# A change to a kernel

A Trainium2 kernel in Tile for eight cores. Each change is traced through the code before it is run; then its result is given, and at the end why.

## The inputs

From the reference program:

~~~python
kernel_name = 'mk_recurrent_d1_jaxref_r4_c27aff'
~~~

The reference program's inputs, by name, type and shape, before any split over the cores:

~~~text
L0_attn_hidden_states: bfloat16 [2, 2048, 1024]
L0_attn_w_qkv: bfloat16 [1536, 1024]
L0_attn_b_qkv: bfloat16 [1536]
L0_attn_w_dense: bfloat16 [1024, 1024]
L0_attn_b_dense: bfloat16 [1024]
L0_ffn_W: bfloat16 [1024, 1024]
L0_ffn_b: bfloat16 [1024]
L0_ffn_A: bfloat16 [1024, 32]
L0_ffn_Bmat: bfloat16 [32, 1024]
L0_ffn_LiMEs: bfloat16 [8, 32]
~~~

## The kernel

This version passes the check below. Lines that stand in the diff are not repeated here, as marked.

~~~python
import numpy as np
import ml_dtypes
import concourse.tile as tile
import concourse.bass as bass
from concourse import mybir
A = mybir.AluOpType
F = mybir.ActivationFunctionType
BF = mybir.dt.bfloat16
F32 = mybir.dt.float32
PSUM = bass.MemoryType.PSUM
X = mybir.AxisListType.X
GROUPS = [list(range(8))]
S = 2048
CH = 256
def input_shard_spec():
    return {
        "L0_attn_w_qkv": (("core_b", "hbm"), None),
        "L0_attn_b_qkv": (("core_b", "hbm"),),
    }
def _consts():
    d = np.arange(0, 32, 2, dtype=np.float32) / 32
    inv = 1.0 / (np.float32(1000000.0) ** d)
    fr = np.outer(np.arange(S, dtype=np.float32), inv)
    emb = np.concatenate([fr, fr], -1).T
    cos = np.tile(np.cos(emb), (4, 1))
    sin = np.tile(np.sin(emb), (4, 1))
    eye = np.eye(128, dtype=np.float32)
    rot32 = np.zeros((32, 32), np.float32)
    for m in range(32):
        if m < 16:
            rot32[m + 16, m] = -1.0
        else:
            rot32[m - 16, m] = 1.0
    rot = np.kron(np.eye(4, dtype=np.float32), rot32)
    reps = []
    for g in range(2):
        r = np.zeros((128, 128), np.float32)
        p = np.zeros((128, 128), np.float32)
# ... lines 39 to 47 stand in the diff
    segs.append((q0, 0, 128, 0, True))
    segs.append((q0, 128, 128, 0, False))
    segs.append((q0 + 1, 128, 128, 0, True))
    lo = max(0, 2 * c - 6)
    for j in range(lo, 2 * c):
        segs.append((j, 0, 256, 0, False))
    if c >= 4:
        j = 2 * c - 7
        segs.append((j, 0, 128, 0, False))
        segs.append((j, 128, 128 if c in (5, 7) else 64, 64, False))
        segs.append((j - 1, 0, 64, 64, False))
        if c >= 6:
            segs.append((3, 0, 256, 64, False))
    return segs
def _slots(c):
    slots, cur, used = [], [], 0
    for kt, q, n, p0, tri in _segments(c):
        while n:
            take = min(n, 512 - used)
            cur.append((kt, q, take, p0, tri, used))
            used += take
            q += take
            n -= take
            if used == 512:
                slots.append((cur, used))
                cur, used = [], 0
# ... lines 74 to 79 stand in the diff
    wqkv, bqkv = ins["L0_attn_w_qkv"], ins["L0_attn_b_qkv"]
    wd, bd = ins["L0_attn_w_dense"], ins["L0_attn_b_dense"]
    W, b, Am, Bm, Li = (ins["L0_ffn_" + k] for k in ("W", "b", "A", "Bmat", "LiMEs"))
    out = outs[0]
    mats_np, cs_np = _consts()
    mats_d = nc.inline_tensor(mats_np, name="mats_c")
# ... lines 86 to 225 stand in the diff
        LiT = P1.tile([32, 8], BF, name="LiT")
        LiS = P1.tile([8, 32], BF, name="LiS")
        Baug = P1.tile([33, 1024], BF, name="Baug")
        bdr = P1.tile([1, 1024], BF, name="bdr")
# ... lines 230 to 259 stand in the diff
                    nc.tensor.matmul(ph[:, 0:8], lhsT=xa[:, k, 128 * u : 128 * u + 128, 1], rhs=AW[:, k, 32:40], start=(k == 0), stop=False)
# ... lines 261 to 278 stand in the diff
            nc.vector.tensor_reduce(m2[:], pm[:], axis=X, op=A.max)
            nc.vector.tensor_scalar(m2[:], m2[:], 1e-6, None, op0=A.max)
            r2 = P1.tile([2, 1], F32, name="r2")
# ... lines 282 to 289 stand in the diff
            nc.vector.tensor_copy(sc2[:], pb[:])
            lg = P1.tile([128, 2, 8], F32, name="lg")
            nc.vector.tensor_scalar(lg[:], hs[:, :, 0, :], sc2[:, 0:1], None, op0=A.mult)
            nc.vector.scalar_tensor_tensor(lg[:], hs[:, :, 1, :], sc2[:, 1:2], lg[:], op0=A.mult, op1=A.add)
            m8 = P1.tile([128, 2, 8], F32, name="m8")
# ... lines 295 to 300 stand in the diff
            nc.vector.tensor_tensor(lg[:], lg[:], sm[:].to_broadcast([128, 2, 8]), op=A.mult)
            for u in range(2):
# ... lines 303 to 308 stand in the diff
            nc.vector.tensor_tensor(mk[:], mk[:], lg[:], op=A.mult)
            nc.vector.tensor_reduce(sm[:], mk[:], axis=X, op=A.add)
            nc.vector.tensor_scalar(sm[:], sm[:], 1e-9, None, op0=A.add)
# ... lines 312 to 390 stand in the diff
~~~

## The check

Each version is built for the chip and then run in the instruction-level simulator with its race detector on. The run must end, and the outputs must be finite and agree with the reference within bounds. A version can fail by a data race, a semaphore race, a deadlock, NaN or inf, wrong values, a read of memory that it has not written, or a refusal by the build. The simulator fills memory that was never written with NaN and refuses most reads of bytes that still belong to an earlier tile. Tile gives a tile its slot at its first write; tiles of one tag take their slots in the order in which the code first writes them, while other ready work may be reordered; a deadlock over slots is found when the kernel is built.

## Change 1, to the kernel above

~~~diff
--- before.py
+++ after.py
@@ -39,9 +39,11 @@
         r[32 * g : 32 * g + 32] = np.tile(np.eye(32, dtype=np.float32), (1, 4))
         p[32 * g : 32 * g + 32] = np.tile(rot32, (1, 4))
         reps += [r, p]
-    mats = np.concatenate([eye, rot] + reps, 1)
+    neg = np.zeros((128, 33), np.float32)
+    neg[:, [0, 1, 32]] = -1.0
+    mats = np.concatenate([eye, rot] + reps + [neg], 1)
     bf = ml_dtypes.bfloat16
-    return mats.astype(bf), np.concatenate([cos, sin], 1).astype(bf)
+    return mats.astype(bf), np.stack([cos, sin], 1).astype(bf)
 def _segments(c):
     segs = []
     q0 = 2 * c
@@ -74,6 +76,32 @@
     if cur:
         slots.append((cur, used))
     return slots
+class _Fill:
+    def __init__(self):
+        self.q = []
+        self.now = 0
+    def add(self, gen, ready=0):
+        e = [gen, ready]
+        self.q.append(e)
+        return e
+    def _step(self, e):
+        r = next(e[0], None)
+        if r is None:
+            self.q.remove(e)
+            return 0.0
+        if isinstance(r, tuple):
+            e[1] = self.now + r[1]
+            return 0.0
+        return r
+    def pull(self, budget):
+        while budget > 0:
+            e = next((e for e in self.q if e[1] <= self.now), None)
+            if e is None:
+                return
+            budget -= self._step(e)
+    def drain(self, e):
+        while e in self.q:
+            self._step(e)
 def kernel(tc, ins, outs):
     nc = tc.nc
     x = ins["L0_attn_hidden_states"]
@@ -86,140 +114,29 @@
     cs_d = nc.inline_tensor(cs_np, name="cossin_c")
     pid = nc.sync.partition_id()
     bq_i = pid // 4
+    ET = mybir.EngineType
     from contextlib import ExitStack
     with ExitStack() as st:
         P1 = st.enter_context(tc.tile_pool(name="p1", bufs=1))
         P2 = st.enter_context(tc.tile_pool(name="p2", bufs=2))
         P3 = st.enter_context(tc.tile_pool(name="p3", bufs=3))
         PP = st.enter_context(tc.tile_pool(name="pp", bufs=6))
+        PS = st.enter_context(tc.tile_pool(name="psnd", bufs=5))
         ps_s = st.enter_context(tc.tile_pool(name="ps_s", bufs=2, space=PSUM))
         ps_c = st.enter_context(tc.tile_pool(name="ps_c", bufs=2, space=PSUM))
         ps_m = st.enter_context(tc.tile_pool(name="ps_m", bufs=2, space=PSUM))
-        mats = P1.tile([128, 768], BF, name="mats")
-        nc.scalar.dma_start(mats[:], mats_d[:, :])
+        st.enter_context(tc.manual_schedule(engines={ET.PE, ET.Activation, ET.SP}))
+        mats = P1.tile([128, 801], BF, name="mats")
         eye, rot = mats[:, 0:128], mats[:, 128:256]
         rep = [(mats[:, 256 + 256 * g : 384 + 256 * g], mats[:, 384 + 256 * g : 512 + 256 * g]) for g in range(2)]
+        neg = mats[:, 768:801]
         wqT = P1.tile([128, 8, 384], BF, name="wqT")
-        nc.sync.dma_start_transpose(wqT[:], wqkv[:, :])
-        cs = P1.tile([128, 2 * S], BF, name="cs")
-        nc.scalar.dma_start(cs[:], cs_d[:, :])
-        bq = P1.tile([128, 2], F32, name="bq")
-        bkv = P1.tile([128, 1], F32, name="bkv")
-        bq_b = P1.tile([128, 2], BF, name="bq_b")
-        bkv_b = P1.tile([128, 1], BF, name="bkv_b")
-        for g in range(2):
-            o = g * 192
-            nc.scalar.dma_start(bq_b[:, g : g + 1], bqkv[o : o + 128].unsqueeze(1))
-            nc.scalar.dma_start(bkv_b[32 * g : 32 * g + 32, :], bqkv[o + 128 : o + 160].unsqueeze(1))
-            nc.scalar.dma_start(bkv_b[64 + 32 * g : 96 + 32 * g, :], bqkv[o + 160 : o + 192].unsqueeze(1))
-        nc.gpsimd.tensor_copy(bq[:], bq_b[:])
-        nc.gpsimd.tensor_copy(bkv[:], bkv_b[:])
         wkv = P1.tile([128, 8, 4, 32], BF, name="wkv")
-        wv4 = wqT[:].rearrange("p k (g c) -> p k g c", g=2)
-        nc.gpsimd.tensor_copy(wkv[:, :, 0:2, :], wv4[:, :, :, 128:160])
-        nc.gpsimd.tensor_copy(wkv[:, :, 2:4, :], wv4[:, :, :, 160:192])
-        ones = P1.tile([128, 128], BF, name="ones")
-        nc.gpsimd.memset(ones[:], 1.0)
-        mhalf = P1.tile([128, 4], F32, name="mhalf")
-        nc.gpsimd.memset(mhalf[:], -0.5)
+        wrow = P1.tile([33, 384], BF, name="wrow")
         QT = [P1.tile([128, S], BF, name=f"QT{g}") for g in range(2)]
         KT = [P1.tile([128, S], BF, name=f"KT{g}") for g in range(2)]
         V = P1.tile([128, 16, 64], BF, name="V")
         xoT = P1.tile([128, 8, 512], BF, name="xoT")
-        def layernorm(xt, n, dst):
-            stt = P3.tile([128, 2, 2, 6], F32, name="stt", tag="stt")
-            mv = P3.tile([128, 2, 2], F32, name="mv", tag="mv")
-            rs = P3.tile([128, 2, 1], F32, name="rs", tag="rs")
-            for i in range(n):
-                for k in range(2):
-                    nc.vector.bn_stats(stt[:, i, k, :], xt[:, i, 512 * k : 512 * k + 512])
-                nc.vector.bn_aggr(mv[:, i, :], stt[:, i, :, :])
-            nc.gpsimd.tensor_scalar(rs[:, 0:n, :], mv[:, 0:n, 1:2], 1e-5, None, op0=A.add)
-            nc.gpsimd.tensor_tensor(rs[:, 0:n, :], rs[:, 0:n, :], mhalf[:, 0:n].unsqueeze(2), op=A.pow)
-            for i in range(n):
-                xn = P3.tile([128, 1024], BF, name="xn", tag="xn")
-                nc.vector.tensor_scalar(xn[:], xt[:, i, :], mv[:, i, 0:1], rs[:, i, :], op0=A.subtract, op1=A.mult)
-                nc.sync.dma_start_transpose(dst[:, :, 128 * i : 128 * i + 128], xn[:])
-        def prep(t):
-            xnT = P2.tile([128, 8, 512], BF, name="xnT", tag="xnT")
-            for u in range(2):
-                r0 = 512 * t + 256 * u
-                xt = P3.tile([128, 2, 1024], BF, name="xt", tag="xt")
-                nc.sync.dma_start(xt[:], x[bass.ds(bq_i, 1), r0 : r0 + 256, :].rearrange("o (n p) d -> p (o n) d", p=128))
-                layernorm(xt, 2, xnT[:, :, 256 * u : 256 * u + 256])
-            tok = slice(512 * t, 512 * t + 512)
-            cos, sin = cs[:, 512 * t : 512 * t + 512], cs[:, S + 512 * t : S + 512 * t + 512]
-            pk = ps_m.tile([128, 512], F32, name="pk", tag="m")
-            for k in range(8):
-                nc.tensor.matmul(pk[:], lhsT=wkv[:, k, :, :].rearrange("p a c -> p (a c)"), rhs=xnT[:, k, :], start=(k == 0), stop=(k == 7))
-            tk = P2.tile([64, 2, 512], BF, name="tk", tag="tk")
-            vT = P2.tile([128, 512], BF, name="vT", tag="vT")
-            nc.vector.scalar_tensor_tensor(tk[:, 0, :], pk[0:64, :], bkv[0:64, :], cos[0:64, :], op0=A.add, op1=A.mult)
-            nc.vector.scalar_tensor_tensor(tk[:, 1, :], pk[0:64, :], bkv[0:64, :], sin[0:64, :], op0=A.add, op1=A.mult)
-            nc.vector.tensor_scalar(vT[64:128, :], pk[64:128, :], bkv[64:128, :], None, op0=A.add)
-            for g in range(2):
-                pr = ps_m.tile([128, 512], F32, name="pr", tag="m")
-                nc.tensor.matmul(pr[:], lhsT=rep[g][0][0:64, :], rhs=tk[:, 0, :], start=True, stop=False)
-                nc.tensor.matmul(pr[:], lhsT=rep[g][1][0:64, :], rhs=tk[:, 1, :], start=False, stop=True)
-                nc.scalar.copy(KT[g][:, tok], pr[:])
-            pv = ps_m.tile([128, 4, 64], BF, name="pv", tag="m")
-            for i in range(4):
-                nc.tensor.transpose(pv[:, i, :], vT[64:128, 128 * i : 128 * i + 128], eye[64:128, 64:128])
-            nc.vector.tensor_copy(V[:, 4 * t : 4 * t + 4, :], pv[:])
-            for g in range(2):
-                pq = ps_m.tile([128, 512], F32, name="pq", tag="m")
-                for k in range(8):
-                    nc.tensor.matmul(pq[:], lhsT=wqT[:, k, 192 * g : 192 * g + 128], rhs=xnT[:, k, :], start=(k == 0), stop=(k == 7))
-                tq = P2.tile([128, 2, 512], BF, name="tq", tag="tq")
-                nc.vector.scalar_tensor_tensor(tq[:, 0, :], pq[:], bq[:, g : g + 1], cos, op0=A.add, op1=A.mult)
-                nc.vector.scalar_tensor_tensor(tq[:, 1, :], pq[:], bq[:, g : g + 1], sin, op0=A.add, op1=A.mult)
-                p2 = ps_m.tile([128, 512], F32, name="p2", tag="m")
-                nc.tensor.matmul(p2[:], lhsT=eye, rhs=tq[:, 0, :], start=True, stop=False)
-                nc.tensor.matmul(p2[:], lhsT=rot, rhs=tq[:, 1, :], start=False, stop=True)
-                nc.vector.tensor_copy(QT[g][:, tok], p2[:])
-        rall = P1.tile([128, 16, 8], F32, name="rall")
-        def attention(c, g, dst):
-            cd = ps_c.tile([128, 512], F32, name="cd", tag="cd")
-            slots = _slots(c)
-            for si, (pieces, w) in enumerate(slots):
-                Ps = []
-                for hp in range(2):
-                    sc = ps_s.tile([128, 2, 512], F32, name="sc", tag="sc")
-                    for kt, q, n, p0, tri, col in pieces:
-                        for hh in range(2):
-                            h = 2 * hp + hh
-                            r = slice(32 * h, 32 * h + 32)
-                            nc.tensor.matmul(sc[:, hh, col : col + n], lhsT=KT[g][r, 128 * kt : 128 * kt + 128],
-                                             rhs=QT[g][r, CH * c + q : CH * c + q + n], start=True, stop=True, tile_position=(32 * h, 0))
-                    P = PP.tile([128, 2, 512], BF, name="P", tag="P")
-                    nc.scalar.activation(P[:, :, 0:w], sc[:, :, 0:w], F.Exp, scale=1.0 / 32)
-                    for kt, q, n, p0, tri, col in pieces:
-                        if tri:
-                            nc.gpsimd.affine_select(P[:, :, col : col + n], P[:, :, col : col + n], [[0, 2], [1, n]], A.is_ge, 0.0, base=0, channel_multiplier=-1)
-                    Ps.append(P)
-                for pi, (kt, q, n, p0, tri, col) in enumerate(pieces):
-                    first = si == 0 and pi == 0
-                    last = si == len(slots) - 1 and pi == len(pieces) - 1
-                    for which in range(2):
-                        for h in range(4):
-                            lhsT = V[p0:128, kt, 32 * g : 32 * g + 32] if which == 0 else ones[p0:128, 0:32]
-                            nc.tensor.matmul(cd[32 * h : 32 * h + 32, 256 * which + q : 256 * which + q + n], lhsT=lhsT,
-                                             rhs=Ps[h // 2][p0:128, h % 2, col : col + n], start=(first and which == 0), stop=(last and which == 1),
-                                             tile_position=(p0, 32 * h), skip_group_check=True)
-            T = P2.tile([128, 256], F32, name="T", tag="T")
-            R = rall[:, 2 * c + g, :]
-            RT = P2.tile([128, 256], F32, name="RT", tag="RT")
-            nc.vector.transpose(T[:], cd[:, 256:512])
-            nc.vector.reciprocal(R, T[:].rearrange("p (b j) -> p b j", j=32)[:, :, 0])
-            nc.vector.transpose(RT[:].rearrange("p (b j) -> p b j", j=32), R.unsqueeze(2).to_broadcast([128, 8, 32]))
-            nc.vector.tensor_tensor(dst, cd[:, 0:256].rearrange("p (s t) -> p s t", t=64), RT[:].rearrange("p (s t) -> p s t", t=64), op=A.mult)
-        xo = P1.tile([128, 4, 1024], BF, name="xo")
-        def own_ln():
-            for i in range(4):
-                for bb in range(2):
-                    nc.sync.dma_start(xo[64 * bb : 64 * bb + 64, i, :], x[bb, bass.ds(pid * 64 + 512 * i, 64), :])
-            for u in range(2):
-                layernorm(xo[:, 2 * u : 2 * u + 2, :], 2, xoT[:, :, 256 * u : 256 * u + 256])
         WT = P1.tile([128, 8, 1024], BF, name="WT")
         wdT = P1.tile([128, 8, 1024], BF, name="wdT")
         AW = P1.tile([128, 8, 40], BF, name="AW")
@@ -230,30 +147,200 @@
         b8 = P1.tile([1, 8], BF, name="b8")
         zpT = P1.tile([33, 512], BF, name="zpT")
         zT = P1.tile([32, 512], BF, name="zT")
-        u_t = P1.tile([128, 4, 1024], BF, name="u_t")
-        def weights():
-            nc.sync.dma_start_transpose(WT[:], W[:, :])
-            nc.sync.dma_start_transpose(wdT[:], wd[:, :])
-            nc.scalar.dma_start(AW[:, :, 0:32], Am[:, :].rearrange("(k p) r -> p k r", p=128))
+        u_t = P1.tile([128, 8, 512], BF, name="u_t")
+        xres = P1.tile([128, 8, 512], BF, name="xres")
+        xo = {}
+        ones = P1.tile([128, 128], BF, name="ones")
+        mhalf = P1.tile([128, 4], F32, name="mhalf")
+        rall = P1.tile([128, 16, 8], F32, name="rall")
+        mxs = P1.tile([128, 8, 2], F32, name="mxs")
+        UNITS = [(0, 256), (256, 256), (512, 512), (1024, 512), (1536, 512)]
+        nu = len(UNITS)
+        stb = [P1.tile([128, n // 128, 33], BF, name=f"stb{i}") for i, (r, n) in enumerate(UNITS)]
+        cst = {}
+        xt = {}
+        def load_x(u):
+            r0, n = UNITS[u]
+            xt[u] = []
+            for r in range(r0, r0 + n, 256):
+                t_ = P3.tile([128, 2, 1024], BF, name="xt", tag="xt")
+                nc.sync.dma_start(t_[:], x[bass.ds(bq_i, 1), r : r + 256, :].rearrange("o (n p) d -> p (o n) d", p=128))
+                xt[u] += [t_[:, 0, :], t_[:, 1, :]]
+        xTs = {}
+        def load_xT(u):
+            r0, n = UNITS[u]
+            xTs[u] = P3.tile([128, 8, 512], BF, name="xT", tag="xT")[:, :, 0:n]
+            nc.sync.dma_start_transpose(xTs[u], x[bass.ds(bq_i, 1), r0 : r0 + n, :].rearrange("o t d -> (o t) d"))
+        def load_cs(u, eng):
+            r0, n = UNITS[u]
+            cst[u] = P3.tile([128, 2, 512], BF, name="cst", tag="cst")[:, :, 0:n]
+            eng.dma_start(cst[u], cs_d[:, :, r0 : r0 + n])
+        load_x(0)
+        nc.sync.dma_start_transpose(wqT[:], wqkv[:, :])
+        nc.scalar.dma_start(mats[:], mats_d[:, :])
+        load_xT(0)
+        load_cs(0, nc.scalar)
+        bq2 = bqkv[:].rearrange("(o g c) -> o g c", o=1, g=2)
+        nc.gpsimd.memset(wrow[:], 0.0)
+        nc.scalar.dma_start(wrow[2:3, 0:256].rearrange("p (g c) -> p g c", g=2), bq2[:, :, 0:128])
+        nc.scalar.dma_start(wrow[2:3, 256:384].rearrange("p (a g c) -> p a g c", a=2, g=2)[:, 0], bq2[:, :, 128:160])
+        nc.scalar.dma_start(wrow[2:3, 256:384].rearrange("p (a g c) -> p a g c", a=2, g=2)[:, 1], bq2[:, :, 160:192])
+        load_x(1)
+        load_xT(1)
+        load_cs(1, nc.sync)
+        load_x(2)
+        load_xT(2)
+        load_cs(2, nc.sync)
+        for s_ in stb:
+            nc.gpsimd.memset(s_[:], 0.0)
+        nc.gpsimd.memset(ones[:], 1.0)
+        nc.gpsimd.memset(mhalf[:], -0.5)
+        nc.gpsimd.memset(zpT[32:33, :], 1.0)
+        wv4 = wqT[:].rearrange("p k (g c) -> p k g c", g=2)
+        nc.vector.tensor_copy(wkv[:, :, 0:2, :], wv4[:, :, :, 128:160])
+        nc.vector.tensor_copy(wkv[:, :, 2:4, :], wv4[:, :, :, 160:192])
+        psum = ps_m.tile([128, 512], F32, name="pws", tag="m")
+        for k in range(8):
+            nc.tensor.matmul(psum[0:33, 0:256], lhsT=neg, rhs=wv4[:, k, :, 0:128], start=(k == 0), stop=False, skip_group_check=True)
+        for k in range(8):
+            nc.tensor.matmul(psum[0:33, 256:384], lhsT=neg, rhs=wkv[:, k, :, :].rearrange("p a c -> p (a c)"), start=False, stop=(k == 7), skip_group_check=True)
+        whi = P1.tile([33, 384], BF, name="whi")
+        nc.scalar.copy(wrow[0:2, :], psum[0:2, 0:384])
+        nc.scalar.copy(whi[32:33, :], psum[32:33, 0:384])
+        nc.vector.tensor_tensor(wrow[32:33, :], psum[32:33, 0:384], whi[32:33, :], op=A.subtract)
+        rstd = [P1.tile([128, n // 128], F32, name=f"rs{i}") for i, (r, n) in enumerate(UNITS)]
+        rsb = [P1.tile([128, n // 128], BF, name=f"rsb{i}") for i, (r, n) in enumerate(UNITS)]
+        def ln_stats(src, mv):
+            stt = P3.tile([128, 2, 6], F32, name="stt", tag="stt")
+            for k in range(2):
+                nc.vector.bn_stats(stt[:, k, :], src[:, 512 * k : 512 * k + 512])
+            nc.vector.bn_aggr(mv, stt[:])
+        def stats(u):
+            nt = UNITS[u][1] // 128
+            E = nc.vector if u == 0 else nc.gpsimd
+            mv = P3.tile([128, 4, 2], F32, name="mv", tag="mv")
+            ve = P3.tile([128, 4], F32, name="ve", tag="ve")
+            for i in range(nt):
+                ln_stats(xt[u][i], mv[:, i, :])
+                yield 0.3
+            s_, v = stb[u], ve[:, 0:nt]
+            E.tensor_scalar(v, mv[:, 0:nt, 1], 1e-5, None, op0=A.add)
+            nc.gpsimd.tensor_tensor(rstd[u][:], v, mhalf[:, 0:nt], op=A.pow)
+            E.tensor_copy(s_[:, :, 0], mv[:, 0:nt, 0])
+            E.tensor_copy(s_[:, :, 32], mv[:, 0:nt, 0])
+            E.tensor_tensor(s_[:, :, 1], mv[:, 0:nt, 0], s_[:, :, 0], op=A.subtract)
+            E.tensor_copy(rsb[u][:], rstd[u][:])
+            E.tensor_tensor(s_[:, :, 2], v, rstd[u][:], op=A.mult)
+        def prep(u):
+            r0, n = UNITS[u]
+            nt = n // 128
+            tok = slice(r0, r0 + n)
+            first = u == 0
+            fsm = n / 2400.0
+            pt = ps_m.tile([128, 2, 512], BF, name="pt", tag="m")
+            for i in range(nt):
+                nc.tensor.transpose(pt[0:33, 0, 128 * i : 128 * i + 128], stb[u][:, i, :], eye)
+                nc.tensor.transpose(pt[:, 1, 128 * i : 128 * i + 128], rsb[u][:, i : i + 1].to_broadcast([128, 128]), eye)
+            yield 0.06 * nt * 2
+            rows = P2.tile([33, 512], BF, name="rows", tag="rows")
+            rB = P2.tile([128, 512], BF, name="rB", tag="rB")
+            crs = P2.tile([128, 2, 512], BF, name="crs", tag="crs")
+            (nc.scalar.copy if first else nc.vector.tensor_copy)(rows[:, 0:n], pt[0:33, 0, 0:n])
+            nc.vector.tensor_copy(rB[:, 0:n], pt[:, 1, 0:n])
+            E = nc.vector if u < 2 else nc.gpsimd
+            for a in range(2):
+                E.tensor_tensor(crs[:, a, 0:n], cst[u][:, a, :], rB[:, 0:n], op=A.mult)
+            cos, sin = crs[:, 0, 0:n], crs[:, 1, 0:n]
+            pk = ps_m.tile([128, 512], F32, name="pk", tag="m")[:, 0:n]
+            for k in range(8):
+                nc.tensor.matmul(pk, lhsT=wkv[:, k, :, :].rearrange("p a c -> p (a c)"), rhs=xTs[u][:, k, :], start=(k == 0), stop=False)
+                yield fsm
+            nc.tensor.matmul(pk, lhsT=wrow[:, 256:384], rhs=rows[:, 0:n], start=False, stop=True)
+            yield fsm
+            tk = P2.tile([64, 2, 512], BF, name="tk", tag="tk")
+            vT = P1.tile([128, 512], BF, name="vT", tag="vT")
+            nc.vector.tensor_tensor(tk[:, 0, 0:n], pk[0:64, :], cos[0:64, :], op=A.mult)
+            nc.vector.tensor_tensor(tk[:, 1, 0:n], pk[0:64, :], sin[0:64, :], op=A.mult)
+            (nc.scalar.copy if first else nc.vector.tensor_copy)(vT[64:128, 0:n], pk[64:128, :])
+            pqs = {}
+            def q_proj(g):
+                pq = ps_m.tile([128, 512], F32, name="pq", tag="m")[:, 0:n]
+                for k in range(8):
+                    nc.tensor.matmul(pq, lhsT=wqT[:, k, 192 * g : 192 * g + 128], rhs=xTs[u][:, k, :], start=(k == 0), stop=False)
+                    yield fsm
+                nc.tensor.matmul(pq, lhsT=wrow[:, 128 * g : 128 * g + 128], rhs=rows[:, 0:n], start=False, stop=True)
+                yield fsm
+                tq = P2.tile([128, 2, 512], BF, name="tq", tag="tq")
+                nc.vector.tensor_tensor(tq[:, 1, 0:n], pq, sin, op=A.mult)
+                nc.vector.tensor_tensor(tq[:, 0, 0:n], pq, cos, op=A.mult)
+                pqs[g] = tq
+            def k_rep(g):
+                pr = ps_m.tile([128, 512], F32, name="pr", tag="m")[:, 0:n]
+                nc.tensor.matmul(pr, lhsT=rep[g][0][0:64, :], rhs=tk[:, 0, 0:n], start=True, stop=False)
+                nc.tensor.matmul(pr, lhsT=rep[g][1][0:64, :], rhs=tk[:, 1, 0:n], start=False, stop=True)
+                (nc.scalar.copy if first else nc.vector.tensor_copy)(KT[g][:, tok], pr)
+                return 2 * fsm
+            def q_rot(g):
+                p2 = ps_m.tile([128, 512], F32, name="p2", tag="m")[:, 0:n]
+                nc.tensor.matmul(p2, lhsT=rot, rhs=pqs[g][:, 1, 0:n], start=True, stop=True)
+                nc.vector.tensor_tensor(QT[g][:, tok], p2, pqs[g][:, 0, 0:n], op=A.add)
+                return fsm
+            def v_tr():
+                pv = ps_m.tile([128, 4, 64], BF, name="pv", tag="m")
+                for i in range(nt):
+                    nc.tensor.transpose(pv[:, i, :], vT[64:128, 128 * i : 128 * i + 128], eye[64:128, 64:128])
+                nc.vector.tensor_tensor(V[:, r0 // 128 : r0 // 128 + nt, :], pv[:, 0:nt, :], rstd[u][:].unsqueeze(2).to_broadcast([128, nt, 64]), op=A.mult)
+                return 0.05 * nt
+            yield from q_proj(0)
+            yield k_rep(0)
+            yield q_rot(0)
+            yield from q_proj(1)
+            yield k_rep(1)
+            yield q_rot(1)
+            yield v_tr()
+        def own_ln(i):
+            mv = P3.tile([128, 4, 2], F32, name="mv", tag="mv")
+            rs = P3.tile([128, 1], F32, name="rso", tag="rso")
+            ln_stats(xo[i], mv[:, 0, :])
+            nc.gpsimd.tensor_scalar(rs[:], mv[:, 0, 1:2], 1e-5, None, op0=A.add)
+            nc.gpsimd.tensor_tensor(rs[:], rs[:], mhalf[:, 0:1], op=A.pow)
+            xn = P2.tile([128, 1024], BF, name="xn", tag="xn")
+            nc.vector.tensor_scalar(xn[:], xo[i][:], mv[:, 0, 0:1], rs[:], op0=A.subtract, op1=A.mult)
+            nc.sync.dma_start_transpose(xoT[:, :, 128 * i : 128 * i + 128], xn[:])
+        def load_own():
+            for bb in range(2):
+                for h in range(2):
+                    src = x[bb, 1024 * h : 1024 * h + 1024, :].rearrange("(c s t) d -> s c t d", s=8, t=32)[bass.ds(pid, 1)]
+                    xo[2 * bb + h] = P2.tile([128, 1024], BF, name="xo", tag="xo")
+                    nc.sync.dma_start(xo[2 * bb + h][:], src.rearrange("s c t d -> (s c) t d"))
+        def load_res():
+            for bb in range(2):
+                for o in range(2):
+                    j = 32 * (2 * bb + o)
+                    src = x[bb, :, 512 * o : 512 * o + 512].rearrange("(c s t) d -> s t c d", s=8, t=32)[bass.ds(pid, 1)]
+                    nc.sync.dma_start(xres[j : j + 32, :, :], src.rearrange("s t c d -> (s t) c d"))
+        def load_small():
+            nc.sync.dma_start(AW[:, :, 0:32], Am[:, :].rearrange("(k p) r -> p k r", p=128))
+            nc.sync.dma_start(LiS[:], Li[:, :])
+            nc.sync.dma_start(Baug[0:32, :], Bm[:, :])
+            nc.sync.dma_start(Baug[32:33, :], b[:].unsqueeze(0))
+            nc.sync.dma_start(bdr[:], bd[:].unsqueeze(0))
+            nc.sync.dma_start(b8[:], b[0:8].unsqueeze(0))
+            nc.gpsimd.tensor_scalar(Baug[0:32, :], Baug[0:32, :], 0.5, None, op0=A.mult)
+        def router():
             nc.gpsimd.tensor_copy(AW[:, :, 32:40], WT[:, :, 0:8])
-            nc.scalar.dma_start(LiS[:], Li[:, :])
-            nc.scalar.dma_start(Baug[0:32, :], Bm[:, :])
-            nc.scalar.dma_start(Baug[32:33, :], b[:].unsqueeze(0))
-            nc.gpsimd.tensor_scalar(Baug[0:32, :], Baug[0:32, :], 0.5, None, op0=A.mult)
-            nc.scalar.dma_start(bdr[:], bd[:].unsqueeze(0))
-            nc.scalar.dma_start(b8[:], b[0:8].unsqueeze(0))
-            nc.gpsimd.memset(zpT[32:33, :], 1.0)
             pl = ps_m.tile([32, 8], BF, name="pl", tag="m")
             nc.tensor.transpose(pl[:], LiS[:], eye[0:8, 0:8])
             nc.vector.tensor_copy(LiT[:], pl[:])
-        def router():
             pz = ps_m.tile([32, 512], F32, name="pz", tag="m")
             for k in range(8):
                 nc.tensor.matmul(pz[:], lhsT=AW[:, k, 0:32], rhs=xoT[:, k, :], start=(k == 0), stop=(k == 7))
+                yield 0.22
             nc.vector.tensor_copy(zT[:], pz[:])
             xa = xoT[:].rearrange("p k (a two) -> p k a two", two=2)
             za = zT[:].rearrange("p (a two) -> p a two", two=2)
             hs = P1.tile([128, 2, 2, 8], F32, name="hs")
+            yield ("wait", 1)
             for u in range(2):
                 ph = ps_m.tile([128, 16], F32, name="ph", tag="m")
                 for k in range(8):
@@ -261,18 +348,21 @@
                 nc.tensor.matmul(ph[:, 0:8], lhsT=ones[0:1, :], rhs=b8[:], start=False, stop=True)
                 nc.tensor.matmul(ph[:, 8:16], lhsT=za[:, 128 * u : 128 * u + 128, 1], rhs=LiT[:], start=True, stop=True)
                 nc.vector.tensor_copy(hs[:, u, :, :].rearrange("p a e -> p (a e)"), ph[:])
+                yield 0.4
             mx = P1.tile([128, 2], F32, name="mx")
             for a in range(2):
                 nc.vector.tensor_reduce(mx[:, a : a + 1], hs[:, :, a, :], axis=mybir.AxisListType.XY, op=A.max, apply_absolute_value=True)
-            mxs = P1.tile([128, 8, 2], F32, name="mxs")
             with tc.collective(replica_groups=GROUPS, shared_outs=[mxs[:]], sems=1) as cc:
                 (recv,) = cc.sems
                 n = cc.remote_dma_broadcast_einops(mxs[:], mx[:], remote_sem=recv, repeat="R p f -> S p R f")
                 cc.wait_inc(recv, n, acquire=[mxs[:]])
+            yield ("wait", 4)
             mg = P1.tile([128, 2], F32, name="mg")
             nc.vector.tensor_reduce(mg[:], mxs[:].rearrange("p r a -> p a r"), axis=X, op=A.max)
             eyef = P1.tile([128, 128], F32, name="eyef")
             nc.gpsimd.tensor_copy(eyef[:], eye)
+            onef = P1.tile([2, 128], F32, name="onef")
+            nc.gpsimd.memset(onef[:], 1.0)
             pm = ps_m.tile([2, 128], F32, name="pm", tag="m")
             nc.tensor.transpose(pm[:], mg[:], eyef[:])
             m2 = P1.tile([2, 1], F32, name="m2")
@@ -282,8 +372,7 @@
             nc.vector.reciprocal(r2[:], m2[:])
             dg = P1.tile([2, 2], F32, name="dg")
             nc.vector.tensor_scalar(dg[:], eyef[0:2, 0:2], r2[:], 0.5, op0=A.mult, op1=A.mult)
-            onef = P1.tile([2, 128], F32, name="onef")
-            nc.gpsimd.memset(onef[:], 1.0)
+            yield ("wait", 1)
             pb = ps_m.tile([128, 2], F32, name="pb", tag="m")
             nc.tensor.matmul(pb[:], lhsT=onef[:], rhs=dg[:], start=True, stop=True)
             sc2 = P1.tile([128, 2], F32, name="sc2")
@@ -295,6 +384,7 @@
             sm = P1.tile([128, 2, 1], F32, name="sm")
             nc.vector.tensor_reduce(sm[:], lg[:], axis=X, op=A.max)
             nc.vector.tensor_tensor(lg[:], lg[:], sm[:].to_broadcast([128, 2, 8]), op=A.subtract)
+            yield ("wait", 1)
             nc.scalar.activation(lg[:], lg[:], F.Exp)
             nc.vector.tensor_reduce(sm[:], lg[:], axis=X, op=A.add)
             nc.vector.reciprocal(sm[:], sm[:])
@@ -303,6 +393,7 @@
                 nc.vector.max(m8[:, u, :], lg[:, u, :])
             mk = P1.tile([128, 2, 8], F32, name="mk")
             nc.vector.tensor_tensor(mk[:], lg[:], m8[:, :, 1:2].to_broadcast([128, 2, 8]), op=A.subtract)
+            yield ("wait", 1)
             nc.scalar.activation(mk[:], mk[:], F.Exp, scale=-2.0)
             nc.vector.tensor_scalar(mk[:], mk[:], 1.0, None, op0=A.add)
             nc.vector.reciprocal(mk[:], mk[:])
@@ -312,79 +403,188 @@
             nc.vector.reciprocal(sm[:], sm[:])
             wb = P1.tile([128, 2, 8], BF, name="wb")
             nc.vector.tensor_tensor(wb[:], mk[:], sm[:].to_broadcast([128, 2, 8]), op=A.mult)
+            yield ("wait", 1)
             pw = ps_m.tile([8, 2, 128], BF, name="pw", tag="m")
             for u in range(2):
                 nc.tensor.transpose(pw[:, u, :], wb[:, u, :], eye)
             wT = P1.tile([8, 256], BF, name="wT")
             nc.vector.tensor_copy(wT[:], pw[:].rearrange("p u a -> p (u a)"))
+            yield ("wait", 1)
             pp = ps_m.tile([32, 256], F32, name="pp", tag="m")
             nc.tensor.matmul(pp[:], lhsT=LiS[:], rhs=wT[:], start=True, stop=True)
             nc.vector.tensor_tensor(zpT[0:32, :].rearrange("p (a two) -> p a two", two=2), za,
                                     pp[:].unsqueeze(2).to_broadcast([32, 256, 2]), op=A.mult)
-        def gate(i):
-            for o in range(2):
-                pg = ps_m.tile([128, 512], F32, name="pg", tag="m")
-                oc = slice(512 * o, 512 * o + 512)
-                for k in range(8):
-                    nc.tensor.matmul(pg[:], lhsT=xoT[:, k, 128 * i : 128 * i + 128], rhs=WT[:, k, oc], start=(k == 0), stop=False)
-                nc.tensor.matmul(pg[:], lhsT=zpT[:, 128 * i : 128 * i + 128], rhs=Baug[:, oc], start=False, stop=True)
-                th = P2.tile([128, 512], F32, name="th", tag="th")
-                nc.scalar.activation(th[:], pg[:], F.Tanh, scale=0.5)
-                nc.vector.scalar_tensor_tensor(u_t[:, i, oc], th[:], 1.0, pg[:], op0=A.add, op1=A.mult)
-        sends = {}
-        def finish(i):
-            snd = sends[i]
-            rcv = P2.tile([128, 8, 2, 64], BF, name="rcv", tag="rcv")
+            yield ("wait", 1)
+        TILES4 = [(bb, o, 32 * (2 * bb + o), slice(512 * o, 512 * o + 512)) for bb in range(2) for o in range(2)]
+        def gate(c):
+            pg = ps_m.tile([128, 512], F32, name="pg", tag="m")
+            for k in range(9):
+                for bb, o, j, oc in TILES4:
+                    tk_ = slice(256 * bb + 32 * c, 256 * bb + 32 * c + 32)
+                    lhsT, rhs = (xoT[:, k, tk_], WT[:, k, oc]) if k < 8 else (zpT[:, tk_], Baug[:, oc])
+                    nc.tensor.matmul(pg[j : j + 32, :], lhsT=lhsT, rhs=rhs, start=(k == 0), stop=(k == 8), tile_position=(0, j), skip_group_check=True)
+                yield 0.22
+            th = P2.tile([128, 512], F32, name="th", tag="th")
+            yield ("wait", 1)
+            nc.scalar.activation(th[:], pg[:], F.Tanh, scale=0.5)
+            nc.vector.scalar_tensor_tensor(u_t[:, c, :], th[:], 1.0, pg[:], op0=A.add, op1=A.mult)
+        sends, recvs = {}, {}
+        def exchange(c):
+            snd = sends[c]
+            rcv = P2.tile([128, 8, 2, 32], BF, name="rcv", tag="rcv")
             with tc.collective(replica_groups=GROUPS, shared_outs=[rcv[:]], sems=1) as cc:
                 (recv,) = cc.sems
                 n = cc.remote_dma_broadcast_einops(rcv[:].rearrange("p r g t -> p r (g t)"), snd[:].rearrange("p s g t -> p (s g t)"),
                                                    remote_sem=recv, rearrange="R p (S c) -> S p R c")
                 cc.wait_inc(recv, n, acquire=[rcv[:]])
-            for o in range(2):
-                oc = slice(512 * o, 512 * o + 512)
-                pd = ps_m.tile([128, 512], F32, name="pd", tag="m")
-                nc.tensor.matmul(pd[:], lhsT=ones[0:1, :], rhs=bdr[:, oc], start=True, stop=False, skip_group_check=True)
-                for k in range(8):
-                    for bb in range(2):
-                        nc.tensor.matmul(pd[64 * bb : 64 * bb + 64, :], lhsT=rcv[:, 4 * bb + k // 2, k % 2, :], rhs=wdT[:, k, oc],
-                                         start=False, stop=(k == 7), tile_position=(0, 64 * bb), skip_group_check=True)
-                tf = P2.tile([128, 512], F32, name="tf", tag="tf")
-                ot = P2.tile([128, 512], BF, name="ot", tag="ot")
-                nc.vector.scalar_tensor_tensor(tf[:], pd[:], 0.5, u_t[:, i, oc], op0=A.mult, op1=A.mult)
-                nc.vector.tensor_tensor(ot[:], tf[:], xo[:, i, oc], op=A.add)
-                og = P2.tile([128, 8, 512], BF, name="og", tag="og")
-                with tc.collective(replica_groups=GROUPS, shared_outs=[og[:]], sems=1) as cc:
-                    (recv,) = cc.sems
-                    n = cc.remote_dma_broadcast_einops(og[:], ot[:], remote_sem=recv, repeat="R p f -> S p R f")
-                    cc.wait_inc(recv, n, acquire=[og[:]])
-                for bb in range(2):
-                    (nc.sync if bb else nc.scalar).dma_start(out[bb, 512 * i : 512 * i + 512, oc].rearrange("(r t) d -> t r d", t=64), og[64 * bb : 64 * bb + 64, :, :])
-        def att(c):
-            if c % 2 == 0:
-                sends[c // 2] = P2.tile([128, 8, 2, 64], BF, name="snd", tag="snd")
+            recvs[c] = rcv
+        def finish(c):
+            exchange(c)
+            if c < 7:
+                yield ("wait", 3)
+            rcv = recvs[c]
+            pd = ps_m.tile([128, 512], F32, name="pd", tag="m")
+            for bb, o, j, oc in TILES4:
+                nc.tensor.matmul(pd[j : j + 32, :], lhsT=ones[0:1, 0:32], rhs=bdr[:, oc], start=True, stop=False, tile_position=(0, j), skip_group_check=True)
+            yield 0.22
+            for k in range(8):
+                for bb, o, j, oc in TILES4:
+                    nc.tensor.matmul(pd[j : j + 32, :], lhsT=rcv[:, 4 * bb + k // 2, k % 2, :], rhs=wdT[:, k, oc],
+                                     start=False, stop=(k == 7), tile_position=(0, j), skip_group_check=True)
+                yield 0.22
+            tf = P2.tile([128, 512], F32, name="tf", tag="th")
+            ot = P2.tile([128, 512], BF, name="ot", tag="ot")
+            nc.vector.scalar_tensor_tensor(tf[:], pd[:], 0.5, u_t[:, c, :], op0=A.mult, op1=A.mult)
+            (nc.vector if c == 7 else nc.gpsimd).tensor_tensor(ot[:], tf[:], xres[:, c, :], op=A.add)
+            og = P2.tile([128, 8, 512], BF, name="og", tag="og")
+            with tc.collective(replica_groups=GROUPS, shared_outs=[og[:]], sems=1) as cc:
+                (recv,) = cc.sems
+                n = cc.remote_dma_broadcast_einops(og[:], ot[:], remote_sem=recv, repeat="R p f -> S p R f")
+                cc.wait_inc(recv, n, acquire=[og[:]])
+            for bb, o, j, oc in TILES4:
+                nc.sync.dma_start(out[bb, CH * c : CH * c + CH, oc].rearrange("(r t) d -> t r d", t=32), og[j : j + 32, :, :])
+        steps = []
+        for c in range(8):
             for g in range(2):
-                s0 = 4 * (c % 2)
-                attention(c, g, sends[c // 2][:, s0 : s0 + 4, g, :])
-        prep(0)
-        prep(1)
-        att(0)
-        att(1)
-        prep(2)
-        att(2)
-        prep(3)
-        own_ln()
-        weights()
-        att(3)
-        router()
-        gate(0)
-        finish(0)
-        att(4)
-        gate(1)
-        finish(1)
-        att(5)
-        gate(2)
-        finish(2)
-        att(6)
-        gate(3)
-        att(7)
-        finish(3)
+                sl = _slots(c)
+                for si, (pieces, w) in enumerate(sl):
+                    steps.append((c, g, si, len(sl), pieces, w))
+        N = len(steps)
+        Pt, cds = {}, {}
+        def qk(s, hp):
+            c, g, si, ns, pieces, w = steps[s]
+            sc = ps_s.tile([128, 2, 512], F32, name="sc", tag="sc")
+            for kt, q, n, p0, tri, col in pieces:
+                for hh in range(2):
+                    h = 2 * hp + hh
+                    r = slice(32 * h, 32 * h + 32)
+                    nc.tensor.matmul(sc[:, hh, col : col + n], lhsT=KT[g][r, 128 * kt : 128 * kt + 128],
+                                     rhs=QT[g][r, CH * c + q : CH * c + q + n], start=True, stop=True, tile_position=(32 * h, 0))
+            return sc
+        def ex(s, hp, sc):
+            c, g, si, ns, pieces, w = steps[s]
+            P = PP.tile([128, 2, 512], BF, name="P", tag="P")
+            nc.scalar.activation(P[:, :, 0:w], sc[:, :, 0:w], F.Exp, scale=1.0 / 32)
+            for kt, q, n, p0, tri, col in pieces:
+                if tri:
+                    nc.gpsimd.affine_select(P[:, :, col : col + n], P[:, :, col : col + n], [[0, 2], [1, n]], A.is_ge, 0.0, base=0, channel_multiplier=-1)
+            Pt[s, hp] = P
+        def pv(s):
+            c, g, si, ns, pieces, w = steps[s]
+            if si == 0:
+                cds[c, g] = ps_c.tile([128, 512], F32, name="cd", tag="cd")
+            cd = cds[c, g]
+            for pi, (kt, q, n, p0, tri, col) in enumerate(pieces):
+                first = si == 0 and pi == 0
+                last = si == ns - 1 and pi == len(pieces) - 1
+                for which in range(2):
+                    for h in range(4):
+                        lhsT = V[p0:128, kt, 32 * g : 32 * g + 32] if which == 0 else ones[p0:128, 0:32]
+                        nc.tensor.matmul(cd[32 * h : 32 * h + 32, 256 * which + q : 256 * which + q + n], lhsT=lhsT,
+                                         rhs=Pt[s, h // 2][p0:128, h % 2, col : col + n], start=(first and which == 0), stop=(last and which == 1),
+                                         tile_position=(p0, 32 * h), skip_group_check=True)
+            if si == ns - 1:
+                if g == 0:
+                    sends[c] = PS.tile([128, 8, 2, 32], BF, name="snd", tag="snd")
+                dst = sends[c][:, :, g, :]
+                T = P1.tile([128, 256], F32, name="T", tag="T")
+                R = rall[:, 2 * c + g, :]
+                RT = P1.tile([128, 256], F32, name="RT", tag="RT")
+                nc.vector.transpose(T[:], cd[:, 256:512])
+                nc.vector.reciprocal(R, T[:].rearrange("p (b j) -> p b j", j=32)[:, :, 0])
+                nc.vector.transpose(RT[:].rearrange("p (b j) -> p b j", j=32), R.unsqueeze(2).to_broadcast([128, 8, 32]))
+                nc.vector.tensor_tensor(dst, cd[:, 0:256].rearrange("p (s t) -> p s t", t=32), RT[:].rearrange("p (s t) -> p s t", t=32), op=A.mult)
+        fill = _Fill()
+        need = {}
+        for _ in stats(0):
+            pass
+        for _ in prep(0):
+            pass
+        for _ in stats(1):
+            pass
+        need[1] = fill.add(prep(1))
+        su2 = fill.add(stats(2))
+        need[2] = fill.add(prep(2))
+        own_done = False
+        def late_loads():
+            load_x(3)
+            load_xT(3)
+            load_cs(3, nc.sync)
+            load_own()
+            load_x(4)
+            load_xT(4)
+            load_cs(4, nc.sync)
+            nc.sync.dma_start_transpose(WT[:], W[:, :])
+            load_small()
+        def later_loads():
+            nc.sync.dma_start_transpose(wdT[:], wd[:, :])
+            load_res()
+            for i, t_ in enumerate((xTs[4][:, 0, 510:512], wdT[:, 7, 1022:1024], xTs[3][:, 0, 510:512])):
+                nc.gpsimd.tensor_copy(mxs[:, i, :], t_)
+        def own_all():
+            for i in range(4):
+                own_ln(i)
+                yield 0.4
+        first_of = {}
+        for s, (c, g, si, ns, pieces, w) in enumerate(steps):
+            first_of.setdefault(c, s)
+        scs = {}
+        scs[0, 0] = qk(0, 0)
+        scs[0, 1] = qk(0, 1)
+        queued = set()
+        for s in range(N + 1):
+            fill.now = s
+            if s == 1:
+                late_loads()
+                fill.add(stats(3), 8)
+                need[3] = fill.add(prep(3), 8)
+                fill.add(own_all(), 10)
+                fill.add(stats(4), 14)
+                need[4] = fill.add(prep(4), 14)
+                fill.add(router(), 22)
+                for c in range(8):
+                    fill.add(gate(c), 24 + 2 * c)
+            if s == 16:
+                later_loads()
+            if s < N:
+                ex(s, 0, scs.pop((s, 0)))
+            if s + 1 < N:
+                c1 = steps[s + 1][0]
+                for u in range(1, nu):
+                    if UNITS[u][0] < CH * c1 + CH and u in need:
+                        fill.drain(need[u])
+                scs[s + 1, 0] = qk(s + 1, 0)
+            fill.pull(0.45)
+            if s < N:
+                ex(s, 1, scs.pop((s, 1)))
+            if s + 1 < N:
+                scs[s + 1, 1] = qk(s + 1, 1)
+            if s >= 1:
+                pv(s - 1)
+                c, g, si, ns, _, _ = steps[s - 1]
+                if si == ns - 1 and g == 1:
+                    fill.add(finish(c), max(s, 27 + 3 * c) if c < 7 else s)
+            fill.pull(0.5)
+        while fill.q:
+            fill.now += 1
+            fill.pull(1000.0)
~~~

### Trace

1. Hunks in order.
- Constants: `neg` [128,33] joins `mats`, and cos/sin are stacked.
- `_Fill`: a Python queue of generators with ready times.
- Pools: `psnd` (5) is added, PE/Activation/SP keep written order, and the block of loads, `layernorm`, `prep`, `attention` and `own_ln` is removed.
- New setup: `wrow`, `stb`, `rsb`, `rstd`; tags `xt`, `xT`, `cst` (3 slots each); `stats`, `prep`, `own_ln` and the loads.
- `router` becomes a generator with `("wait", k)` yields. `gate` and `finish` work on 8 chunks in four column tiles.
- The attention loop is split into `qk`, `ex` and `pv`, with `fill.pull` between them.

2. PSUM. `sc` takes 2 banks × 2, `cd` 2 and tag `m` 2, which makes 8. In the weight sums, the matmul at `start=(k == 0)` on columns 0:256 clears the bank's bits over quadrants 0 and 1. Columns 256:384 follow with `start=False`, find clear bits and overwrite, then add. That agrees with the Trainium skill's PSUM page. In `gate` each of the four 32-partition outputs is its own quadrant, so four `start` flags do not clear each other.

3. SBUF bytes per partition.
- p1: about 100,994 (WT and wdT 32,768; QT and KT 16,384; xoT, u_t and xres 24,576; wqT 6,144; the rest small).
- p3: 12,288 + 24,576 + 6,144 + 300 = 43,308.
- p2: `og` 16,384, eight tags' worth at 4,096 or 2,048 each making 32,768, total 49,152.
- pp: 12,288. psnd: 5,120.

The sum is 210,862. Padding small tiles to 32 bytes adds under 1,000. The SBUF page leaves about 208 KiB, so the total fits narrowly.

4. Slots of `xt`. Loads (0), (1) and (2a) fill three slots; (2b) waits for `stats(0)`, which needs only xt 0. `load_x(3)` waits for `stats(1)` and `stats(2)`, which are DVE/Pool work and independent of later SP entries. `load_xT(4)` waits for `prep(1)`'s matmuls, and these need nothing behind it on SP. `xo[2]` waits for a DVE read of `xo[0]`, whose `xn` slot is free. No cycle arises here.

5. Does a drain run `prep(u)` before `stats(u)` is traced? `drain` steps only its own entry and `su2` is unused. Columns per chunk are 384, 896, 1408, 1920, 2176, 2240, 2432, 2496, so slots are 1, 2, 3, 4, 5, 5, 5, 5. First steps of chunks are 0, 2, 6, 12, 20, 30, 40, 50, and N = 60.
- s=1: `prep(1)` is drained. The two pulls then take all four 0.3 yields of `stats(2)`.
- s=2: `stats(2)` ends, while `prep(2)` is drained only at s=5.
- s=8: `stats(3)` is stepped. It ends at s=9, before the drain for unit 3 at s=19.

The statistics therefore precede their readers in the text.

6. Continuing the queue. With fsm = 0.2133, each pull takes three matmul yields.
- `prep(3)`: s=9 to 15a. `own_all`: 15a to 16a. `stats(4)`: 16a to 17a.
- `prep(4)`: 0.48 at 17a, 18 yields through 20a, k_rep/q_rot at 20b, nine yields through 22a, k_rep/q_rot at 22b, v_tr at 23a.
- `router` (ready 22) starts at 23a: pz k=0,1; 23b k=2..4; 24a k=5..7.

7. What happens when the router waits? `pull` picks `next((e for e in self.q if e[1] <= self.now), None)`, so a waiting entry is skipped, not obeyed as a barrier. Gates were added with `fill.add(gate(c), 24 + 2 * c)`, giving `gate(0)` ready time 24.
- 24b: router yields `("wait", 1)`, ready 25; `gate(0)` traces k=0,1,2.
- 25a: router traces both `ph` groups (0.4 each).
- 25b: router traces `mx` and the collective, then `("wait", 4)`, ready 29; `gate(0)` traces k=3,4,5.
- 26a: `gate(0)` traces k=6,7,8.

8. At k=8 the operands are `(zpT[:, tk_], Baug[:, oc])`, all 33 rows of `zpT`. Who has written them by then? `nc.gpsimd.memset(zpT[32:33, :], 1.0)` writes row 32 only. Rows 0:32 are written by `nc.vector.tensor_tensor(zpT[0:32, :]...` near the router's end. From s=29 the router goes pm at 29, pb at 30, first Exp at 31, second Exp at 32, pw at 33, pp and `zpT` at 34. The write is eight loop steps after the read in the text.

9. Could the dependency tracker reorder this? Dependencies follow traced accesses: the gate's read precedes the write, so the only edge makes the write wait for the read. PE also keeps its written order, and the write depends on `pp`, a later PE matmul behind the gate's matmuls. On every schedule rows 0:32 are therefore unwritten at `gate(0)`'s ninth round. `zpT` lies in p1 under its own tag, so no other tile could have filled those bytes. Gates 1 (k=8 at 27b), 2 (29a) and 3 (31a) do the same.

10. Does a slot deadlock at the build come earlier, in tag `m`? At 29a `pm` is written while `pg1` awaits its Tanh and `pg2` is mid-group. PE blocks on `pm` until Tanh(1) and the `nc.vector.scalar_tensor_tensor` behind it have read `pg1`. That Tanh is traced in the same pull, after `ex(29, 0)`, whose `qk(29, 0)` was traced earlier. ACT reaches it, and VectorE the `scalar_tensor_tensor` behind it, without PE's help, so `pm` gets its slot. At 30a `pb` reuses `pm`'s slot, and at 33a `pw` has only `pg4` beside it. No cycle is found through s=34.

11. Remaining places, briefly. `sends` has 5 slots: `sends[5]` is first written at s=35, and `exchange(0)` is traced at 29b, so a slot frees. `mxs[:, i, :]` copies are [128,2] on Pool in SBUF, legal and ordered before the collective by the `mxs` overlap. `wrow[32:33]` subtracts `whi[32:33]` with one PSUM operand, which is legal.

12. Weighing. The read of `zpT[0:32]` by the gate matmuls before any write is certain on every schedule. Nothing at build time is seen to stop the kernel first. The bytes hold the NaN fill, so the same fault could be named by its NaN in `pg`, but its first manifestation is the operand read itself. The forecast is a failure as a read of never-written memory, with NaN as the next likeliest name.

Verdict before the run: it reads memory that it has not written, or goes out of bounds (chance of passing: 5 in 100).

### Result

The version read memory that it had not written, or went out of bounds.

~~~text
concourse.bass_interp.WorkerFailure: Worker process crashed during simulation: 1 (exit code 1), 2 (exit code 1), 3 (exit code 1), 4 (exit code 1), 5 (exit code 1), 6 (exit code 1), 7 (exit code 1), 8 (exit code 1)
Worker 1 raised RuntimeError: Attempt to read data for sbuf tensor zpT_140 (id: 24) accessed memory that's partially uninitialized
(The other workers' errors are in this exception's `raised`, and on stderr.)
~~~

## Trying a fix

Steps 7 to 9 hold the fault. The message's `zpT_140 (id: 24)`, raised by worker 1, is `zpT`; "partially" fits row 32 alone being set. A repair must trace gates after the router, without holding `m` slots, and `finish(c)` after `gate(c)`, with at most two `rcv` tiles outstanding.

~~~diff
--- before.py
+++ after.py
@@ -418,4 +418,6 @@
         TILES4 = [(bb, o, 32 * (2 * bb + o), slice(512 * o, 512 * o + 512)) for bb in range(2) for o in range(2)]
         def gate(c):
+            while route in fill.q:
+                yield ("wait", 1)
             pg = ps_m.tile([128, 512], F32, name="pg", tag="m")
             for k in range(9):
@@ -430,4 +432,5 @@
             nc.vector.scalar_tensor_tensor(u_t[:, c, :], th[:], 1.0, pg[:], op0=A.add, op1=A.mult)
         sends, recvs = {}, {}
+        gates, fins = {}, {}
         def exchange(c):
             snd = sends[c]
@@ -440,7 +443,11 @@
             recvs[c] = rcv
         def finish(c):
+            while c > 1 and fins[c - 2] in fill.q:
+                yield ("wait", 1)
             exchange(c)
             if c < 7:
                 yield ("wait", 3)
+            while gates[c] in fill.q:
+                yield ("wait", 1)
             rcv = recvs[c]
             pd = ps_m.tile([128, 512], F32, name="pd", tag="m")
@@ -562,7 +569,7 @@
                 fill.add(stats(4), 14)
                 need[4] = fill.add(prep(4), 14)
-                fill.add(router(), 22)
+                route = fill.add(router(), 22)
                 for c in range(8):
-                    fill.add(gate(c), 24 + 2 * c)
+                    gates[c] = fill.add(gate(c), 36 + 2 * c)
             if s == 16:
                 later_loads()
@@ -584,5 +591,5 @@
                 c, g, si, ns, _, _ = steps[s - 1]
                 if si == ns - 1 and g == 1:
-                    fill.add(finish(c), max(s, 27 + 3 * c) if c < 7 else s)
+                    fins[c] = fill.add(finish(c), max(s, 27 + 3 * c) if c < 7 else s)
             fill.pull(0.5)
         while fill.q:
~~~

The router leaves the queue at s=35, so every gate reads a complete `zpT`, and each `finish(c)` follows its write of `u_t`. Exchanges 0 and 1 still precede `sends[5]` and `sends[6]`; exchange 2 comes near s=46, before `sends[7]` at s=55. No memory is added, and the `m` tiles stay in a releasable order. The remaining risk is a race or a wrong value that the read error hid. Chance of passing: 77 in 100.

The patched version passed the check.

The pass confirms the order that the patch sets, and it shows no race or wrong value that the read error hid; the patched version was not run on a chip. It cures the fault and adds more order than needed. "A repair must trace gates after the router" is too strict: only the ninth round, which reads `zpT`, has to follow. "with at most two `rcv` tiles outstanding" is not shown to be a requirement: a third tile would wait for its slot. "exchange 2 comes near s=46" is false: `finish(0)` leaves the queue at s=45, but `finish(1)` stands ahead of `finish(2)` and takes what the gates leave of each pull until s=51. Exchange 2 is traced there, still before `sends[7]` at s=55. The `fins` wait gives up early exchanges, and no run tested it alone. The patch also gives up the overlap that gates 0 to 4 had with the router, for the eight rounds that do not read `zpT` too. `prep(u)` still relies on queue timing to follow `stats(u)`: `su2` is unused.

## Why change 1 failed

The deciding rule comes from the code: `pull` passes over a sleeping entry, and Tile orders accesses only as they are traced. The lines were safe before the change because `router()` ran whole before `gate(0)`. A chip (not run) would be harmed too: the code multiplies whatever those rows hold into `pg`, and from there it reaches `u_t` and the output.

The trace in hindsight. The forecast was right, by the real cause; steps 7 and 8 decided it. The recount confirms their numbers, the 60 steps and the 210,862 bytes.

Step 3 is false in one count: "eight tags' worth at 4,096 or 2,048 each". Besides `og`, p2 holds ten tags, six at 4,096 and four at 2,048 bytes; the 32,768 stands.

Step 9 lists gates 1, 2 and 3. Gate 4 reads at s=33, also before the write.

The result settles the doubt of step 12 between an unwritten read and NaN, and shows that no build refusal came first, as the total of step 3 and the forecast of step 10 said. The check finds no further fault in the patched version. Since the patch also adds the `fins` order, the pass does not show that the change had only this fault.

To carry over. When straight-line calls become generators in a skip-if-sleeping queue, check that each consumer's reads are traced only after the writes whose values they need; ready times alone do not order them, and Tile cannot restore an order that the text has lost.
